# A change to a kernel

A Trainium2 kernel in raw Bass. Each change is traced through the code before it is run; then its result is given, and at the end why.

## The inputs

The reference program's inputs, by name, type and shape:

~~~text
x: float32 [16, 64, 256]
ctx_2048: float32 [16, 64, 256]
L0_xattn_w_in: float32 [192, 64]
L0_xattn_b_in: float32 [192]
L0_xattn_w_out: float32 [64, 64]
L0_xattn_b_out: float32 [64]
L0_xattn_w_ct: float32 [64, 64]
L0_xattn_b_ct: float32 [64]
L0_ffn_gate_w: float32 [8, 256]
L0_ffn_w1: float32 [8, 128, 256]
L0_ffn_w2: float32 [8, 256, 128]
L0_ffn_w3: float32 [8, 128, 256]
L0_ffn_ws1: float32 [128, 256]
L0_ffn_ws2: float32 [256, 128]
L0_ffn_ws3: float32 [128, 256]
~~~

## The kernel

This version passes the check below. Parts that the changes do not touch are left out, as marked.

~~~python
from contextlib import ExitStack
import concourse.bass as bass
from concourse import mybir
F32 = mybir.dt.float32
BF16 = mybir.dt.bfloat16
U32 = mybir.dt.uint32
ALU = mybir.AluOpType
ACT = mybir.ActivationFunctionType
P = 128
B, C, T = 16, 64, 256
PAIRS = B * C // P
HALVES = 4 * PAIRS
H, D = 8, 8
HG = 4
BAND = 64
W = P + BAND
NE, INTER = 8, 128
PARTS = 3
SPAN = PARTS * D
MROW = 96
EPS = 1e-5
NEG = -3.0e38
SLOTS = 5
LOADS = 3
TURNS = 2 * PARTS - 1
LOOP_LO, LOOP_HI = 2, PAIRS - 2
def experts_of(s):
    return [NE] if s == 0 else [2 * s - 2, 2 * s - 1]
class Link:
    def __init__(self, eng, sem):
        self.eng, self.sem, self.base, self.n = eng, sem, 0, 0
    def __call__(self, ins):
        self.n += 1
        ins.then_inc(self.sem, 1)
        return self.n
    def at(self, n=None):
        return self.base + (n or self.n)
    def enter(self, i, per):
        self.start, self.per = self.base + self.n, per
        self.base, self.n = (i - LOOP_LO) * per + self.start, 0
    def leave(self):
        assert self.n == self.per, f"{self.n} links in an iteration"
        self.base, self.n = self.start + (LOOP_HI - LOOP_LO) * self.per, 0
def build(nc, x, ctx_in, w_qk, b_qk, w_v, b_v, w_o, w_ct, b_ct, w_gate, w_1, w_3, w_2, out):
    with ExitStack() as st:
        def sb(name, shape, dt=F32):
            return st.enter_context(nc.sbuf_tensor(name, shape, dt))
        def ps(name, shape):
            return st.enter_context(nc.psum_tensor(name, shape, F32))
        def sem(name):
            return st.enter_context(nc.semaphore(name))
        s_ps = ps("s_ps", [P, 2, 512])
        st_ps = ps("st_ps", [P, 2, 512])
        h_ps = ps("h_ps", [P, 512])
        y_ps = ps("y_ps", [P, 512])
        pv_ps = ps("pv_ps", [P, 512])
        m_ps = ps("m_ps", [P, 512])
        q_dram = nc.dram_tensor("q_parts", (2, PARTS, D * H, T), BF16, kind="Internal").ap()
        k_dram = nc.dram_tensor("k_parts", (2, TURNS, D * H, T), BF16, kind="Internal").ap()
# ... lines 60 to 63 left out
        wo = sb("wo", [P, 2, C])
        wct = sb("wct", [P, P])
        bct = sb("bct", [P, 1])
        gw = sb("gw", [P, 2, NE])
        w1 = sb("w1", [P, 2, (NE + 1) * INTER])
        w3 = sb("w3", [P, 2, (NE + 1) * INTER])
        w2 = sb("w2", [P, NE + 1, T])
# ... lines 71 to 101 left out
        xn2 = sb("xn2", [P, T])
        xn2T = sb("xn2T", [P, 2, P])
        gT = sb("gT", [NE, P])
        gtop, gdif, gexp, gsum, grec = (sb("gtop", [P, 8]), sb("gdif", [P, NE]), sb("gexp", [P, NE]),
                                        sb("gsum", [P, 1]), sb("grec", [P, 1]))
        prob, ptop, pidx, pidf = sb("prob", [P, NE]), sb("ptop", [P, 8]), sb("pidx", [P, 8], U32), sb("pidf", [P, 2])
        pick, comb, combT, crow, cb = (sb("pick", [P, 2, NE]), sb("comb", [P, NE]), sb("combT", [NE, P]),
                                       sb("crow", [1, NE * P]), sb("cb", [P, NE * P]))
        th = sb("th", [P, 2 * P])
        u = sb("u", [P, 2, 2 * P])
        h3 = sb("h3", [P, 2, 2 * P])
        g = sb("g", [P, 2, 2 * P])
        gwt = sb("gwt", [P, 2, 2, P])
        res = sb("res", [P, T])
        NAMES = """x_in ctx_in w_qk_in w_v_in w_o_in w_ct_in w_gate_in w_ffn_in parts_out row_in crow_in out_done
            consts_ready head_ready mrest_ready mid_ready dup_ready x2k_ready zeros_ready ident_ready ks_ready
            ve1_ready rs1_ready xn_ready v_done vnext_ready v_ready qk_done part1_ready rest_ready part2_ready parts_ready
            s_done max_done mparts_ready mt_done mt_ready st_done exp_done band_done pv_done pv_read
            oT_ready o_done y_ready ct_done x2_ready ve2_ready rs2_ready xn2_ready xt_done xt_ready
            gt_done gt_ready g_done gdif_ready gexp_ready comb_ready combt_done combt_ready cb_ready
            up_done tanh_done silu_ready branch_ready hidden_ready gated_ready down_done res_ready
            dve_link pool_link held_sync held_pool held_vector held_tensor held_scalar""".split()
        S = {n: sem(n) for n in NAMES}
        loaded = [sem(f"loaded{j}") for j in range(4)]
        def at(r, value):
            i, low = r
            return value(i) if value(low) > 0 else 0
        def run(eng, body, link=None, per=0):
            for i in range(-1, LOOP_LO):
                body((i, i))
            with eng.Fori(LOOP_LO, LOOP_HI) as i:
                if link:
                    link.enter(i, per)
                body((i, LOOP_LO))
                if link:
                    link.leave()
            for i in range(LOOP_HI, PAIRS + 2):
                body((i, i))
        def has_half(k):
            return 0 <= k < HALVES
        def has_pair(p):
            return 0 <= p < PAIRS
        def buffer_free(o, s):
            return lambda i: SLOTS * (i + o) + {0: 0, 1: -1}.get(s, s - 1)
        block = st.enter_context(nc.Block())
        @block.sync
        def _(sp):
            sp.dma_start(xin[:, :], x[0:P, :]).then_inc(S["x_in"], 16)
            sp.dma_start(wqk[:, :, :], w_qk).then_inc(S["w_qk_in"], 16)
            sp.dma_start(bqk[:, :], b_qk).then_inc(S["w_qk_in"], 16)
            sp.dma_start(wv[:, :], w_v).then_inc(S["w_v_in"], 16)
            sp.dma_start(bv[:, :, :], b_v.to_broadcast([P, 2 * P])).then_inc(S["w_v_in"], 16)
            sp.dma_start(w1[:, :, :], w_1.rearrange("(c p) e -> p c e", p=P)).then_inc(S["w_ffn_in"], 16)
            def later_weights():
                sp.dma_start(wo[:, :, :], w_o).then_inc(S["w_o_in"], 16)
                sp.dma_start(wct[:, :], w_ct).then_inc(S["w_ct_in"], 16)
                sp.dma_start(bct[:, :], b_ct).then_inc(S["w_ct_in"], 16)
                sp.dma_start(gw[:, :, :], w_gate.rearrange("(c p) e -> p c e", p=P)).then_inc(S["w_gate_in"], 16)
                sp.dma_start(w3[:, :, :], w_3.rearrange("(c p) e -> p c e", p=P)).then_inc(S["w_ffn_in"], 16)
            def stacks(i, low, off):
                slot = off % 4
                b, hh = slot // 2, slot % 2
                pair = (i + off // 4, low + off // 4)
                sp.wait_ge(S["st_done"], at((i, low), lambda i: 4 * (4 * i + off - 4 + 1))).then_inc(S["held_sync"], 1)
                sp.wait_ge(S["parts_out"], at(pair, lambda p: 16 * 4 * (p + 1))).then_inc(S["held_sync"], 1)
                if pair[1] == 0:
                    sp.wait_ge(S["zeros_ready"], 2 + slot // 2)
                    sp.wait_ge(S["ks_ready"], 1 + slot // 2)
                for dst, src, turn in ((qs, q_dram, 0), (ks, k_dram, D)):
                    v0 = src[b].rearrange("a (d h) t -> (a d) (h t)", h=H)[0:SPAN, HG * hh * T:HG * (hh + 1) * T]
                    three = bass.AP(tensor=v0.tensor, offset=v0.offset, ap=[[turn * H * T, PARTS], [H * T, SPAN], [1, HG * T]])
                    sp.dma_start(dst[0:PARTS * SPAN, slot, :, :].rearrange("r h t -> r (h t)"), three).then_inc(loaded[slot], 16)
                sp.dma_start(qs[MROW:MROW + PARTS, slot, :, :], zrows[:, :].rearrange("a (h t) -> a h t", h=HG)).then_inc(loaded[slot], 16)
            def body(r):
                i, low = r
                for j in range(4):
                    klow = 4 * low + j
                    if j != 1 and has_half(klow + 3):
                        stacks(i, low, j + 3)
                    if j == 1 and has_pair(low + 2):
                        sp.wait_ge(S["xn_ready"], at(r, lambda i: i + 2)).then_inc(S["held_sync"], 1)
                        sp.dma_start(xin[:, :], x[bass.ds((i + 2) * P, P), :]).then_inc(S["x_in"], 16)
                    if has_half(klow + 1):
                        off = j + 1
                        slot, par = off % 4, off % 2
                        sp.wait_ge(S["mt_ready"], at(r, lambda i: 4 * i + off + 1)).then_inc(S["held_sync"], 1)
                        dst = qs[MROW:MROW + PARTS, slot, :, :].rearrange("a h (q t) -> a (h q) t", q=2)
                        sp.dma_start(dst, mt[:, par, :]).then_inc(S["row_in"], 16)
                    if j == 1 and has_half(klow + 3):
                        stacks(i, low, j + 3)
                    if j == 3 and low == -1:
                        later_weights()
                    if j == 1 and low == 0:
                        sp.dma_start(w2[:, :, :], w_2).then_inc(S["w_ffn_in"], 16)
                    if j == 2 and has_pair(low):
                        sp.wait_ge(S["x2_ready"], at(r, lambda i: i)).then_inc(S["held_sync"], 1)
                        sp.dma_start(ctx[:, :], ctx_in[bass.ds(i * P, P), :]).then_inc(S["ctx_in"], 16)
                        sp.dma_start(xres[:, :], x[bass.ds(i * P, P), :]).then_inc(S["ctx_in"], 16)
                    if j == 0 and has_pair(low + 1):
                        sp.wait_ge(S["parts_ready"], at(r, lambda i: i + 2)).then_inc(S["held_sync"], 1)
                        sp.wait_ge(S["dup_ready"], at(r, lambda i: i + 2)).then_inc(S["held_sync"], 1)
                        sp.wait_ge(loaded[3], at(r, lambda i: 16 * LOADS * (i + 1))).then_inc(S["held_sync"], 1)
                        for b in range(2):
                            for t, (dram, n) in enumerate(((q_dram, PARTS), (k_dram, TURNS))):
                                sp.dma_start(dram[b].rearrange("a r t -> r a t"),
                                             parts[C * b:C * b + C, t, 0:n, :]).then_inc(S["parts_out"], 16)
                    if j == 2 and has_pair(low - 2):
                        sp.wait_ge(S["res_ready"], at(r, lambda i: i - 1)).then_inc(S["held_sync"], 1)
                        sp.dma_start(out[bass.ds((i - 2) * P, P), :], res[:, :]).then_inc(S["out_done"], 16)
                    if j == 3 and has_pair(low - 1):
                        sp.wait_ge(S["combt_ready"], at(r, lambda i: i)).then_inc(S["held_sync"], 1)
                        sp.wait_ge(S["cb_ready"], at(r, lambda i: i - 1)).then_inc(S["held_sync"], 1)
                        sp.dma_start(crow[:, :].rearrange("a (e t) -> a e t", e=NE), combT[:, :]).then_inc(S["crow_in"], 16)
            run(sp, body)
            sp.wait_ge(S["out_done"], 16 * (PAIRS + 1))
        @block.scalar
        def _(act):
            def exp(r, j, n):
                i, low = r
                kt, g0 = n // 2, 2 * (n % 2)
                act.wait_ge(S["st_done"], at(r, lambda i: 4 * (4 * i + j) + n + 1))
                if n == 0:
                    act.wait_ge(S["pv_done"], at(r, lambda i: 4 * i + j - 1))
                act.activation(pt[:, j % 2, kt, g0:g0 + 2, :], st_ps[:, n % 2, 0:2 * W].rearrange("p (h w) -> p h w", h=2),
                               ACT.Exp, scale=float(D) ** -0.5).then_inc(S["exp_done"], 1)
            def max_rows(r, j):
                act.wait_ge(S["mt_done"], at(r, lambda i: 4 * i + j + 2))
                if has_half(4 * r[1] + j):
                    act.wait_ge(S["st_done"], at(r, lambda i: 4 * (4 * i + j) + 2))
                act.wait_ge(S["row_in"], at(r, lambda i: 16 * (4 * i + j)))
                act.copy(mt[:, (j + 1) % 2, :], st_ps[0:PARTS * 2 * HG, 1, 2 * W:]).then_inc(S["mt_ready"], 1)
            def tanh(r, o, s):
                n = len(experts_of(s)) * P
                act.wait_ge(S["up_done"], at(r, lambda i: SLOTS * (i + o) + s + 1))
                act.wait_ge(S["silu_ready"], at(r, lambda i: SLOTS * (i + o) + s))
                act.activation(th[:, 0:n], h_ps[:, 0:n], ACT.Tanh, scale=0.5).then_inc(S["tanh_done"], 1)
                act.wait_ge(S["hidden_ready"], at(r, buffer_free(o, s)))
                act.activation(h3[:, s % 2, 0:n], h_ps[:, 2 * P:2 * P + n], ACT.Identity, scale=0.5).then_inc(S["branch_ready"], 1)
            def body(r):
                i, low = r
                mid, tail, new = has_pair(low - 1), has_pair(low - 2), has_pair(low + 1)
                for j in range(4):
                    here = has_half(4 * low + j)
                    if here:
                        exp(r, j, 0)
                    if j == 0 and new:
                        act.wait_ge(S["qk_done"], at(r, lambda i: i + 2))
                        act.wait_ge(S["parts_out"], at(r, lambda i: 16 * 4 * (i + 1)))
                        for t in range(2):
                            act.activation(parts[:, t, 0, :], m_ps[:, T * t:T * t + T], ACT.Identity,
                                           bias=bqk[:, t:t + 1]).then_inc(S["part1_ready"], 1)
                    if has_half(4 * low + j + 1):
                        max_rows(r, j)
                    if here:
                        exp(r, j, 1)
                    if j == 0 and new:
                        act.wait_ge(S["rest_ready"], at(r, lambda i: i + 2))
                        act.copy(parts[:, :, 1, :], rest[:, :, :]).then_inc(S["part2_ready"], 1)
                    if j == 0 and new:
                        act.wait_ge(S["part2_ready"], at(r, lambda i: i + 2))
                        act.copy(parts[:, 1, PARTS:TURNS, :], parts[:, 1, 0:TURNS - PARTS, :]).then_inc(S["dup_ready"], 1)
                    if j == 0 and has_pair(low):
                        act.wait_ge(S["vnext_ready"], at(r, lambda i: i + 1))
                        act.wait_ge(S["pv_done"], at(r, lambda i: 4 * i))
                        act.copy(v[:, :, :, :, 0:D].rearrange("p a b h d -> p (a b h) d"),
                                 vnext[:, :, :].rearrange("p a (h d) -> p (a h) d", d=D)).then_inc(S["v_ready"], 1)
                    if j == 0 and tail:
                        tanh(r, -2, 3)
                    if j == 1 and tail:
                        tanh(r, -2, 4)
                    if j == 2 and mid:
                        act.wait_ge(S["xt_done"], at(r, lambda i: i))
                        act.wait_ge(S["up_done"], at(r, lambda i: SLOTS * (i - 1)))
                        act.copy(xn2T[:, :, :].rearrange("p c t -> p (c t)"), m_ps[:, 0:2 * P]).then_inc(S["xt_ready"], 1)
                    if here:
                        exp(r, j, 2)
                    if j == 3 and mid:
                        tanh(r, -1, 2)
                    if j == 2 and mid:
                        act.wait_ge(S["gt_done"], at(r, lambda i: i))
                        act.copy(gT[:, :], m_ps[0:NE, 0:P]).then_inc(S["gt_ready"], 1)
                        tanh(r, -1, 0)
                    if here:
                        exp(r, j, 3)
                    if j == 3 and mid:
                        act.wait_ge(S["combt_done"], at(r, lambda i: i))
                        act.wait_ge(S["crow_in"], at(r, lambda i: 16 * (i - 1)))
                        act.copy(combT[:, :], m_ps[0:NE, 0:P]).then_inc(S["combt_ready"], 1)
                    if j == 2 and mid:
                        act.wait_ge(S["x2_ready"], at(r, lambda i: i))
                        act.wait_ge(S["res_ready"], at(r, lambda i: i - 1))
                        act.copy(x2k[:, :], x2[:, :]).then_inc(S["x2k_ready"], 1)
                        act.wait_ge(S["gdif_ready"], at(r, lambda i: i))
                        act.activation(gexp[:, :], gdif[:, :], ACT.Exp, accum_out=gsum[:, :]).then_inc(S["gexp_ready"], 1)
                        tanh(r, -1, 1)
            run(act, body)
        @block.gpsimd
        def _(pool):
# ... lines 300 to 302 left out
            def zero_keys(half):
                two = slice(2 * half, 2 * half + 2)
                link(pool.memset(ks[:, two, :, :].rearrange("p a b c -> p (a b c)").bitcast(U32), 0))
                return lambda: pool.memset(ks[MROW:MROW + PARTS, two, :, :], -1.0).then_inc(S["ks_ready"], 1)
            def constants():
                link(pool.memset(ident[:, :], 0.0))
# ... lines 309 to 320 left out
            def normalize(r, p, n, src, ve, nm, rs, dst, used):
                pool.wait_ge(S[f"ve{n}_ready"], at(r, lambda i: i + p + 1))
                pool.tensor_tensor(rs[:, :], ve[:, :], mhalf[:, :], ALU.pow).then_inc(S[f"rs{n}_ready"], 1)
                pool.wait_ge(S[used], at(r, lambda i: i + p))
                pool.wait_ge(S[f"rs{n}_ready"], at(r, lambda i: i + p + 1)).then_inc(S["held_pool"], 1)
                pool.tensor_scalar(dst[:, :], src[:, :], nm[:, 0:1], rs[:, 0:1], ALU.add,
                                   ALU.mult).then_inc(S["xn_ready" if n == 1 else "xn2_ready"], 1)
            def band_cut(r, j, kt):
                pool.wait_ge(S["exp_done"], at(r, lambda i: 4 * (4 * i + j) + 2 * kt + 2)).then_inc(S["held_pool"], 1)
                edge = BAND * (1 + kt)
                low_side = pt[:, j % 2, kt, :, 0:edge]
                high_side = pt[:, j % 2, kt, :, edge:W]
                pool.affine_select(out=low_side, in_=low_side, compare_op=ALU.is_ge, fill=0.0,
                                   base=BAND - BAND * kt, pattern=[[0, HG], [1, edge]],
                                   channel_multiplier=-1).then_inc(S["band_done"], 1)
                pool.affine_select(out=high_side, in_=high_side, compare_op=ALU.is_ge, fill=0.0,
                                   base=BAND + BAND * kt - edge, pattern=[[0, HG], [-1, W - edge]],
                                   channel_multiplier=1).then_inc(S["band_done"], 1)
            def spread(r, o):
                pool.wait_ge(S["gated_ready"], at(r, lambda i: 4 * (i + o)))
                pool.wait_ge(S["crow_in"], at(r, lambda i: 16 * (i + o + 1))).then_inc(S["held_pool"], 1)
                pool.partition_broadcast(cb[:, :], crow[:, :], P).then_inc(S["cb_ready"], 1)
            def hidden(r, o, s):
                n = len(experts_of(s)) * P
                pool.wait_ge(S["silu_ready"], at(r, lambda i: SLOTS * (i + o) + s + 1))
                pool.wait_ge(S["branch_ready"], at(r, lambda i: SLOTS * (i + o) + s + 1))
                if s == 0:
                    pool.wait_ge(S["down_done"], at(r, lambda i: SLOTS * (i + o)))
                    dst = gwt[:, 0, 0, :]
                else:
                    pool.wait_ge(S["gated_ready"], at(r, lambda i: 4 * (i + o) + max(s - 2, 0)))
                    dst = g[:, s % 2, :]
                pool.tensor_tensor(dst, u[:, s % 2, 0:n], h3[:, s % 2, 0:n], ALU.mult).then_inc(S["hidden_ready"], 1)
            def weigh(r, o, s):
                e0 = experts_of(s)[0]
                if s == 1:
                    pool.wait_ge(S["cb_ready"], at(r, lambda i: i + o + 1))
                pool.wait_ge(S["hidden_ready"], at(r, lambda i: SLOTS * (i + o) + s + 1))
                if s > 1:
                    pool.wait_ge(S["down_done"], at(r, lambda i: SLOTS * (i + o) + s - 1))
                pool.tensor_tensor(gwt[:, s % 2, :, :].rearrange("p e t -> p (e t)"), g[:, s % 2, :],
                                   cb[:, e0 * P:(e0 + 2) * P], ALU.mult).then_inc(S["gated_ready"], 1)
            def body(r):
                i, low = r
                mid, tail = has_pair(low - 1), has_pair(low - 2)
                for j in range(4):
                    here = has_half(4 * low + j)
                    if j == 0 and low == -1:
                        minus = zero_keys(0)
                        normalize(r, 1, 1, xin, ve1, nm1, rs1, xn, "v_done")
                        constants()
                        pool.wait_ge(S["ident_ready"], 2)
                        minus()
                        pool.wait_ge(S["ks_ready"], 1)
                    if j == 0 and tail:
                        weigh(r, -2, 1)
                    if j == 1 and tail:
                        hidden(r, -2, 3)
                        weigh(r, -2, 3)
                    if j == 3 and mid:
                        hidden(r, -1, 1)
                    if here:
                        band_cut(r, j, 0)
                    if j == 0 and has_pair(low + 1):
                        pool.wait_ge(S["parts_out"], at(r, lambda i: 16 * 4 * (i + 1)))
                        pool.wait_ge(S["part2_ready"], at(r, lambda i: i + 2))
                        pool.tensor_tensor(parts[:, :, 2, :], rest[:, :, :], parts[:, :, 1, :],
                                           ALU.subtract).then_inc(S["parts_ready"], 1)
                    if j == 0 and low == -1:
                        minus = zero_keys(1)
                        pool.wait_ge(S["pool_link"], link.at())
                        minus()
                        pool.wait_ge(S["ks_ready"], 2)
                    if j == 0 and tail:
                        weigh(r, -2, 2)
                    if j == 1 and mid:
                        normalize(r, -1, 2, x2, ve2, nm2, rs2, xn2, "xt_done")
                    if j == 1 and tail:
                        hidden(r, -2, 4)
                        weigh(r, -2, 4)
                    if j == 2 and mid:
                        hidden(r, -1, 0)
                    if j == 3 and mid:
                        hidden(r, -1, 2)
                    if j == 2 and has_pair(low + 2):
                        normalize(r, 2, 1, xin, ve1, nm1, rs1, xn, "v_done")
                    if here:
                        band_cut(r, j, 1)
                    if j == 3 and mid:
                        spread(r, -1)
            run(pool, body)
        @block.vector
        def _(dve):
# ... lines 414 to 416 left out
            def zero_queries(half):
                two = slice(2 * half, 2 * half + 2)
                dve.memset(qs[:, two, :, :].rearrange("p a b c -> p (a b c)").bitcast(U32), 0).then_inc(S["zeros_ready"], 1)
            def norm_stats(src, stat, mv, ve, nm, ready):
                link(dve.bn_stats(stat[:, :], src[:, :]))
                dve.wait_ge(S["dve_link"], link.at()).then_inc(S["held_vector"], 1)
                link(dve.bn_aggr(mv[:, :], stat[:, :]))
                dve.wait_ge(S["dve_link"], link.at())
                dve.tensor_scalar(nm[:, :], mv[:, 0:1], -1.0, None, ALU.mult)
                dve.tensor_scalar(ve[:, :], mv[:, 1:2], EPS, None, ALU.add).then_inc(S[ready], 1)
            def row_max(r, j, n):
                qt = n // 2
                dve.wait_ge(S["s_done"], at(r, lambda i: 4 * (4 * i + j + 2) + n + 1)).then_inc(S["held_vector"], 1)
                for hd in range(2):
                    col = 2 * (2 * (n % 2) + hd) + qt
                    ins = dve.tensor_tensor_reduce(masked[:, 2 * n + hd, :], s_ps[:, n % 2, W * hd:W * hd + W], band[:, qt, :], 1.0, NEG,
                                                   ALU.add, ALU.max, mx[:, j % 2, col:col + 1])
                ins.then_inc(S["max_done"], 1)
            def max_head(r, j):
                dve.wait_ge(S["mt_done"], at(r, lambda i: 4 * i + j + 1))
                dve.wait_ge(S["max_done"], at(r, lambda i: 4 * (4 * i + j + 3)))
                dve.tensor_copy(mparts[:, j % 2, 0, :], mx[:, j % 2, :]).then_inc(S["head_ready"], 1)
            def max_part(r, j, step):
# ... lines 440 to 450 left out
            def divide_turn(r, b, p):
                dve.wait_ge(S["pv_done"], at(r, lambda i: 4 * (i + p) + 2 * b + 2))
                dve.transpose(o1[:, :, :].rearrange("p a b -> p (a b)"), pv_ps[:, :]).then_inc(S["pv_read"], 1)
            def divide_recip(r, b, p):
                dve.wait_ge(S["pv_read"], at(r, lambda i: 2 * (i + p) + b + 1))
                link(dve.reciprocal(rden[:, :], o1[:, :, D]))
            def divide(r, b, p):
                link(dve.tensor_tensor(o2[:, :, 0:D], o1[:, :, 0:D], rden[:, :].unsqueeze(2).to_broadcast([P, 16, D]), ALU.mult))
            def divide_back(r, b, p):
                dve.wait_ge(S["o_done"], at(r, lambda i: i + p))
                dve.transpose(oT[:, b, :], o2[:, :, :].rearrange("p a b -> p (a b)")).then_inc(S["oT_ready"], 1)
            def silu(r, o, s):
                n = len(experts_of(s)) * P
                dve.wait_ge(S["branch_ready"], at(r, lambda i: SLOTS * (i + o) + s + 1))
                dve.wait_ge(S["hidden_ready"], at(r, buffer_free(o, s)))
                dve.scalar_tensor_tensor(out=u[:, s % 2, 0:n], in0=th[:, 0:n], scalar=1.0, in1=h_ps[:, 0:n],
                                         op0=ALU.add, op1=ALU.mult).then_inc(S["silu_ready"], 1)
            def first_rest(r):
                dve.wait_ge(S["part1_ready"], at(r, lambda i: 2 * (i + 2)))
                dve.wait_ge(S["parts_ready"], at(r, lambda i: i + 1))
                for t in range(2):
                    ins = dve.scalar_tensor_tensor(out=rest[:, t, :], in0=m_ps[:, T * t:T * t + T],
                                                   scalar=bqk[:, t:t + 1], in1=parts[:, t, 0, :],
                                                   op0=ALU.add, op1=ALU.subtract)
                ins.then_inc(S["rest_ready"], 1)
            def next_v(r):
                if r[1] == -1:
                    dve.wait_ge(S["w_v_in"], 32)
                dve.wait_ge(S["v_done"], at(r, lambda i: i + 2))
                dve.wait_ge(S["v_ready"], at(r, lambda i: i + 1))
                dve.tensor_tensor(vnext[:, :, :].rearrange("p a d -> p (a d)"), m_ps[:, 0:2 * P],
                                  bv[:, :, :].rearrange("p a d -> p (a d)"), ALU.add).then_inc(S["vnext_ready"], 1)
            def gate(r):
                dve.wait_ge(S["ctx_in"], at(r, lambda i: 32 * i))
                dve.wait_ge(S["ct_done"], at(r, lambda i: i - 1))
                dve.wait_ge(S["o_done"], at(r, lambda i: i))
                dve.scalar_tensor_tensor(out=y[:, :], in0=m_ps[:, 0:T], scalar=0.0, in1=ctx[:, :],
                                         op0=ALU.max, op1=ALU.mult).then_inc(S["y_ready"], 1)
            def residual(r):
                if r[1] == 1:
                    dve.wait_ge(S["w_ct_in"], 32)
                dve.wait_ge(S["x2k_ready"], at(r, lambda i: i - 1))
                dve.wait_ge(S["xn2_ready"], at(r, lambda i: i - 1))
                dve.wait_ge(S["ct_done"], at(r, lambda i: i))
                dve.scalar_tensor_tensor(out=x2[:, :], in0=m_ps[:, 0:T], scalar=bct[:, 0:1], in1=xres[:, :],
                                         op0=ALU.add, op1=ALU.add).then_inc(S["x2_ready"], 1)
                dve.wait_ge(S["x2_ready"], at(r, lambda i: i))
                norm_stats(x2, stat2, mv2, ve2, nm2, "ve2_ready")
            def result(r):
                dve.wait_ge(S["x2k_ready"], at(r, lambda i: i - 1))
                dve.wait_ge(S["out_done"], at(r, lambda i: 16 * (i - 1)))
                dve.wait_ge(S["down_done"], at(r, lambda i: SLOTS * (i - 1)))
                dve.tensor_tensor(res[:, :], y_ps[:, 0:T], x2k[:, :], ALU.add).then_inc(S["res_ready"], 1)
            def body(r):
                i, low = r
                mid, tail, new = has_pair(low - 1), has_pair(low - 2), has_pair(low + 1)
                for j in range(4):
                    ahead = has_half(4 * low + j + 2)
# ... lines 509 to 517 left out
                        dve.memset(o2[:, :, :], 1.0).then_inc(S["consts_ready"], 1)
                        for e in range(NE):
                            dve.memset(iota8[:, e:e + 1], float(e)).then_inc(S["consts_ready"], 1)
                        dve.wait_ge(S["w_qk_in"], 32)
                    if j == 0 and ahead:
                        row_max(r, j, 1)
                    if j == 0 and new:
                        first_rest(r)
                    if j == 3 and mid:
                        dve.wait_ge(S["gexp_ready"], at(r, lambda i: i))
                        link(dve.reciprocal(grec[:, :], gsum[:, :]))
                        rec_at = link.n
                        silu(r, -1, 1)
                    if j == 0 and ends:
                        divide_turn(r, b, p)
                    if j == 3 and mid:
                        dve.wait_ge(S["dve_link"], link.at(rec_at))
                        link(dve.tensor_scalar(prob[:, :], gexp[:, :], grec[:, 0:1], None, ALU.mult))
                        prob_at = link.n
                    if j != 0 and ahead:
                        row_max(r, j, 1)
                    if j == 3 and mid:
                        dve.wait_ge(S["dve_link"], link.at(prob_at)).then_inc(S["held_vector"], 1)
                        link(dve.max(ptop[:, :], prob[:, :]))
                        top_at = link.n
# ... lines 543 to 561 left out
                    if j == 3 and mid:
                        dve.wait_ge(S["dve_link"], link.at(float_at))
                        for n in range(2):
                            link(dve.tensor_scalar(pick[:, n, :], iota8[:, :], pidf[:, n:n + 1], ptop[:, n:n + 1],
                                                   ALU.is_equal, ALU.mult))
                        pick_at = link.n
                    if ahead:
                        row_max(r, j, 3)
                    if j == 3 and mid:
                        dve.wait_ge(S["dve_link"], link.at(pick_at))
                        dve.wait_ge(S["combt_done"], at(r, lambda i: i - 1))
                        dve.tensor_tensor(comb[:, :], pick[:, 0, :], pick[:, 1, :], ALU.add).then_inc(S["comb_ready"], 1)
                    if j == 1 and mid:
                        residual(r)
                    if ahead:
                        max_head(r, j)
                    if ahead:
                        max_part(r, j, 0)
                    if ends:
                        dve.wait_ge(S["dve_link"], link.at(divided))
                        divide_back(r, b, p)
                    if ahead:
                        max_part(r, j, 1)
                    if ahead:
                        max_part(r, j, 2)
                    if j == 0 and tail:
                        silu(r, -2, 3)
                    if j == 2 and mid:
                        silu(r, -1, 0)
                    if j == 2 and has_pair(low):
                        divide_turn(r, 0, 0)
# ... lines 593 to 599 left out
                    if j == 0 and low == -1:
                        zero_queries(1)
                        dve.wait_ge(S["ident_ready"], 2)
                    if j == 1 and tail:
                        silu(r, -2, 4)
                    if j == 2 and tail:
                        result(r)
                    if j == 2 and mid:
# ... lines 608 to 612 left out
                    if j == 3 and mid:
                        silu(r, -1, 2)
            run(dve, body, link, DVE_LINKS)
        @block.tensor
        def _(pe):
            def scores(r, j, n):
                slot, qt, g0 = (j + 2) % 4, n // 2, 2 * (n % 2)
                if n == 0:
                    pe.wait_ge(loaded[slot], at(r, lambda i: 16 * LOADS * (i + (j + 2) // 4 + 1)))
                pe.wait_ge(S["max_done"], at(r, lambda i: 4 * (4 * i + j + 2) + n - 1))
                for hd in range(2):
                    ins = pe.matmul(s_ps[:, n % 2, W * hd:W * hd + W], qs[:, slot, g0 + hd, P * qt:P * qt + P],
                                    ks[:, slot, g0 + hd, BAND * qt:BAND * qt + W], start=True, stop=True)
                ins.then_inc(S["s_done"], 1)
            def scores_t(r, j, n):
                kt, g0 = n // 2, 2 * (n % 2)
                if n == 0:
                    pe.wait_ge(S["row_in"], at(r, lambda i: 16 * (4 * i + j + 1)))
                pe.wait_ge(S["exp_done"], at(r, lambda i: 4 * (4 * i + j) + n - 1))
                if n == 3 and has_half(4 * r[1] + j + 1):
                    pe.wait_ge(S["mt_ready"], at(r, lambda i: 4 * i + j + 2))
                for hd in range(2):
                    ins = pe.matmul(st_ps[:, n % 2, W * hd:W * hd + W], ks[:, j, g0 + hd, P * kt:P * kt + P],
                                    qs[:, j, g0 + hd, BAND * kt:BAND * kt + W], start=True, stop=True)
                ins.then_inc(S["st_done"], 1)
            def turn_max(r, j):
                pe.wait_ge(S["exp_done"], at(r, lambda i: 4 * (4 * i + j)))
                pe.wait_ge(S["mt_ready"], at(r, lambda i: 4 * i + j + 1))
                if r[1] == -1:
                    pe.wait_ge(S["ident_ready"], 2)
                pe.wait_ge(S["mparts_ready"], at(r, lambda i: 4 * i + j + 2))
                pe.matmul(st_ps[0:PARTS * 2 * HG, 1, 2 * W:], mparts[:, (j + 1) % 2, :, :].rearrange("p a b -> p (a b)"), identb[:, :],
                          start=True, stop=True).then_inc(S["mt_done"], 1)
            def probs_v(r, j, kt):
# ... lines 647 to 649 left out
                if kt == 0:
                    pe.wait_ge(S["v_ready"], at(r, lambda i: i + (j + 3) // 4))
                    if hh == 0:
                        pe.wait_ge(S["pv_read"], at(r, lambda i: (4 * i + j - 1) // 2 if isinstance(i, int) else 2 * i + (j - 1) // 2))
                for gq in range(HG):
                    ins = pe.matmul(pv_ps[32 * gq:32 * gq + 32, T * hh + BAND * kt:T * hh + BAND * kt + W],
                                    v[:, kt, b, HG * hh + gq, :], pt[:, (j - 1) % 2, kt, gq, :],
                                    start=(kt == 0), stop=(kt == 1), skip_group_check=True)
                if kt == 1:
                    ins.then_inc(S["pv_done"], 1)
            def up(r, o, s):
                es = experts_of(s)
                pe.wait_ge(S["silu_ready"], at(r, lambda i: SLOTS * (i + o) + s))
                pe.wait_ge(S["branch_ready"], at(r, lambda i: SLOTS * (i + o) + s))
                if s == 0:
                    pe.wait_ge(S["xt_ready"], at(r, lambda i: i + o + 1))
                    if r[1] + o == 0:
                        pe.wait_ge(S["w_ffn_in"], 48)
                for t, w in enumerate((w1, w3)):
                    for n, e in enumerate(es):
                        c0 = (2 * t + n) * P
                        for c in range(2):
                            ins = pe.matmul(h_ps[:, c0:c0 + P], w[:, c, e * INTER:(e + 1) * INTER], xn2T[:, c, :],
                                            start=(c == 0), stop=(c == 1))
                ins.then_inc(S["up_done"], 1)
            def down(r, o, s):
                es = experts_of(s)
                if s == 0:
                    pe.wait_ge(S["hidden_ready"], at(r, lambda i: SLOTS * (i + o) + 1))
                    pe.wait_ge(S["res_ready"], at(r, lambda i: i + o))
                else:
                    pe.wait_ge(S["gated_ready"], at(r, lambda i: 4 * (i + o) + s))
                for n, e in enumerate(es):
                    ins = pe.matmul(y_ps[:, 0:T], gwt[:, s % 2, n, :], w2[:, e, :],
                                    start=(s == 0), stop=(s == SLOTS - 1 and n == 1))
                ins.then_inc(S["down_done"], 1)
            def qk(r):
                pe.wait_ge(S["combt_ready"], at(r, lambda i: i - 1))
                if r[1] == -1:
                    pe.wait_ge(S["w_qk_in"], 32)
                pe.wait_ge(S["xn_ready"], at(r, lambda i: i + 2))
                for t in range(2):
                    ins = pe.matmul(m_ps[:, T * t:T * t + T], wqk[:, t, :], xn[:, :], start=True, stop=True)
                ins.then_inc(S["qk_done"], 1)
            def project_v(r):
                pe.wait_ge(S["part1_ready"], at(r, lambda i: 2 * (i + 2)))
                pe.wait_ge(S["rest_ready"], at(r, lambda i: i + 2))
                if r[1] == -1:
                    pe.wait_ge(S["w_v_in"], 32)
                for kt in range(2):
                    ins = pe.matmul(m_ps[:, P * kt:P * kt + P], xn[:, P * kt:P * kt + P], wv[:, :], start=True, stop=True)
                ins.then_inc(S["v_done"], 1)
            def project_o(r):
                pe.wait_ge(S["vnext_ready"], at(r, lambda i: min(i + 2, PAIRS) if isinstance(i, int) else i + 2))
                if r[1] == 1:
                    pe.wait_ge(S["w_o_in"], 16)
                pe.wait_ge(S["oT_ready"], at(r, lambda i: 2 * i))
                for b in range(2):
                    for hh in range(2):
                        ins = pe.matmul(m_ps[C * b:C * b + C, 0:T], wo[:, hh, :], oT[:, b, T * hh:T * hh + T],
                                        start=(hh == 0), stop=(hh == 1))
                ins.then_inc(S["o_done"], 1)
            def project_ct(r):
                if r[1] == 1:
                    pe.wait_ge(S["w_ct_in"], 32)
                pe.wait_ge(S["y_ready"], at(r, lambda i: i))
                pe.matmul(m_ps[:, 0:T], wct[:, :], y[:, :], start=True, stop=True).then_inc(S["ct_done"], 1)
            def turn_x(r):
                pe.wait_ge(S["x2_ready"], at(r, lambda i: i))
                pe.wait_ge(S["xn2_ready"], at(r, lambda i: i))
                for c in range(2):
                    ins = pe.transpose(m_ps[:, P * c:P * c + P], xn2[:, P * c:P * c + P], ident[:, :])
                ins.then_inc(S["xt_done"], 1)
            def logits(r):
                if r[1] == 1:
                    pe.wait_ge(S["w_gate_in"], 16)
                pe.wait_ge(S["xt_ready"], at(r, lambda i: i))
                for c in range(2):
                    ins = pe.matmul(m_ps[0:NE, 0:P], gw[:, c, :], xn2T[:, c, :], start=(c == 0), stop=(c == 1))
                ins.then_inc(S["gt_done"], 1)
            def turn_logits(r):
                pe.wait_ge(S["gt_ready"], at(r, lambda i: i)).then_inc(S["held_tensor"], 1)
                pe.transpose(m_ps[:, 0:NE], gT[:, :], ident[0:NE, 0:NE]).then_inc(S["g_done"], 1)
            def turn_comb(r):
                pe.wait_ge(S["gdif_ready"], at(r, lambda i: i))
                pe.wait_ge(S["comb_ready"], at(r, lambda i: i))
                pe.transpose(m_ps[0:NE, 0:P], comb[:, :], ident[:, :]).then_inc(S["combt_done"], 1)
            def body(r):
                i, low = r
                mid, tail, new = has_pair(low - 1), has_pair(low - 2), has_pair(low + 1)
                for j in range(4):
                    here, ahead, rows, back = (has_half(4 * low + j + d) for d in (0, 2, 1, -1))
                    def s(n):
                        if ahead:
                            scores(r, j, n)
                    def t(n):
                        if n == 1 and rows:
                            turn_max(r, j)
                        if here:
                            scores_t(r, j, n)
                    def pv(*kts):
                        if back:
                            for kt in kts:
                                probs_v(r, j, kt)
                    t(0)
                    s(0)
                    if j == 0:
                        if new:
                            qk(r)
                        s(1)
                        t(1)
                        s(2)
                        pv(0, 1)
                        s(3)
                        if tail:
                            up(r, -2, 3)
                        t(2)
                        t(3)
                        if new:
                            project_v(r)
                        if tail:
                            down(r, -2, 1)
                    if j == 1:
                        s(1)
                        t(1)
                        s(2)
                        if mid:
                            project_o(r)
                        pv(0, 1)
                        s(3)
                        if mid:
                            project_ct(r)
                        if tail:
                            down(r, -2, 2)
                            up(r, -2, 4)
                        t(2)
                        t(3)
                        if tail:
                            down(r, -2, 3)
                    if j == 2:
                        s(1)
                        t(1)
                        s(2)
                        if mid:
                            turn_x(r)
                        t(2)
                        s(3)
                        if mid:
                            logits(r)
                            up(r, -1, 0)
                        pv(0, 1)
                        if tail:
                            down(r, -2, 4)
                        if mid:
                            turn_logits(r)
                        t(3)
                        if mid:
                            up(r, -1, 1)
                    if j == 3:
                        if mid:
                            down(r, -1, 0)
                        s(1)
                        t(1)
# ... lines 813 to 816 left out
                        if mid:
                            up(r, -1, 2)
                        t(3)
                        if mid:
                            turn_comb(r)
            run(pe, body)
DVE_LINKS = 16
_IN = ["x", "ctx_in", "w_qk", "b_qk", "w_v", "b_v", "w_o", "w_ct", "b_ct", "w_gate", "w_1", "w_3", "w_2"]
def kernel(x, ctx_2048, L0_xattn_w_in, L0_xattn_b_in, L0_xattn_w_out, L0_xattn_b_out, L0_xattn_w_ct, L0_xattn_b_ct,
# ... lines 826 to 831 left out
    def twice(m):
        z = np.zeros_like(m)
        return np.block([[m, z], [z, m]])
    q_k = w_in[:2 * C].reshape(2, H, D, C).transpose(0, 3, 2, 1).reshape(2, C, C)
    b_qk = b_in[:2 * C].reshape(2, H, D).transpose(2, 1, 0).reshape(C, 2)
    w_o = np.zeros((HG, 32, 2, C), w_in.dtype)
    w_o[:, :D] = a["L0_xattn_w_out"].T.reshape(2, HG, D, C).transpose(1, 2, 0, 3)
    w_o[0, D, 0] = a["L0_xattn_b_out"]
    ins = {
        "x": a["x"].reshape(B * C, T), "ctx_in": a["ctx_2048"].reshape(B * C, T),
        "w_qk": np.stack([twice(q_k[0]), twice(q_k[1])], axis=1), "b_qk": np.concatenate([b_qk, b_qk]),
        "w_v": twice(w_in[2 * C:].T), "b_v": np.tile(b_in[2 * C:], 4).reshape(1, 2 * P),
        "w_o": w_o.reshape(P, 2, C),
        "w_ct": twice(a["L0_xattn_w_ct"]), "b_ct": np.tile(a["L0_xattn_b_ct"], 2).reshape(P, 1),
        "w_gate": a["L0_ffn_gate_w"].T,
        "w_1": np.concatenate([a["L0_ffn_w1"].transpose(2, 0, 1).reshape(T, NE * INTER), a["L0_ffn_ws1"].T], axis=1),
        "w_3": np.concatenate([a["L0_ffn_w3"].transpose(2, 0, 1).reshape(T, NE * INTER), a["L0_ffn_ws3"].T], axis=1),
        "w_2": np.concatenate([a["L0_ffn_w2"].transpose(2, 0, 1), a["L0_ffn_ws2"].T[:, None]], axis=1),
    }
    nc = bacc.Bacc("TRN2", target_bir_lowering=False, num_devices=1)
    arrays, args = {}, []
    for name in _IN:
        t = np.ascontiguousarray(ins[name])
        arrays[f"in_{name}"] = t
        args.append(nc.dram_tensor(f"in_{name}", t.shape, mybir.dt.from_np(t.dtype), kind="ExternalInput").ap())
    args.append(nc.dram_tensor("out_0", (B * C, T), F32, kind="ExternalOutput").ap())
# ... lines 858 to 861 left out
~~~

## The check

Each version is built for the chip and then run in the instruction-level simulator with its race detector on. The run must end, and the outputs must be finite and agree with the reference within bounds. A version can fail by a data race, a semaphore race, a deadlock, NaN or inf, wrong values, a read of memory that it has not written, or a refusal by the build. The simulator fills memory that was never written with NaN and refuses most reads of bytes that still belong to an earlier tile.

## Change 1, to the kernel above

~~~diff
--- before.py
+++ after.py
@@ -141,6 +141,8 @@
             return 0 <= k < HALVES
         def has_pair(p):
             return 0 <= p < PAIRS
+        def h_bank(r, o, s):
+            return s_ps[:, 0, :] if r[1] + o == PAIRS - 1 and s % 2 else h_ps[:, :]
         def buffer_free(o, s):
             return lambda i: SLOTS * (i + o) + {0: 0, 1: -1}.get(s, s - 1)
         block = st.enter_context(nc.Block())
@@ -152,12 +154,11 @@
             sp.dma_start(wv[:, :], w_v).then_inc(S["w_v_in"], 16)
             sp.dma_start(bv[:, :, :], b_v.to_broadcast([P, 2 * P])).then_inc(S["w_v_in"], 16)
             sp.dma_start(w1[:, :, :], w_1.rearrange("(c p) e -> p c e", p=P)).then_inc(S["w_ffn_in"], 16)
-            def later_weights():
-                sp.dma_start(wo[:, :, :], w_o).then_inc(S["w_o_in"], 16)
-                sp.dma_start(wct[:, :], w_ct).then_inc(S["w_ct_in"], 16)
-                sp.dma_start(bct[:, :], b_ct).then_inc(S["w_ct_in"], 16)
-                sp.dma_start(gw[:, :, :], w_gate.rearrange("(c p) e -> p c e", p=P)).then_inc(S["w_gate_in"], 16)
-                sp.dma_start(w3[:, :, :], w_3.rearrange("(c p) e -> p c e", p=P)).then_inc(S["w_ffn_in"], 16)
+            sp.dma_start(wo[:, :, :], w_o).then_inc(S["w_o_in"], 16)
+            sp.dma_start(wct[:, :], w_ct).then_inc(S["w_ct_in"], 16)
+            sp.dma_start(bct[:, :], b_ct).then_inc(S["w_ct_in"], 16)
+            sp.dma_start(gw[:, :, :], w_gate.rearrange("(c p) e -> p c e", p=P)).then_inc(S["w_gate_in"], 16)
+            sp.dma_start(w3[:, :, :], w_3.rearrange("(c p) e -> p c e", p=P)).then_inc(S["w_ffn_in"], 16)
             def stacks(i, low, off):
                 slot = off % 4
                 b, hh = slot // 2, slot % 2
@@ -189,10 +190,9 @@
                         sp.dma_start(dst, mt[:, par, :]).then_inc(S["row_in"], 16)
                     if j == 1 and has_half(klow + 3):
                         stacks(i, low, j + 3)
-                    if j == 3 and low == -1:
-                        later_weights()
-                    if j == 1 and low == 0:
-                        sp.dma_start(w2[:, :, :], w_2).then_inc(S["w_ffn_in"], 16)
+                    if j < 3 and low == 0:
+                        third = slice(3 * j, 3 * j + 3)
+                        sp.dma_start(w2[:, third, :], w_2[:, third, :]).then_inc(S["w_ffn_in"], 16)
                     if j == 2 and has_pair(low):
                         sp.wait_ge(S["x2_ready"], at(r, lambda i: i)).then_inc(S["held_sync"], 1)
                         sp.dma_start(ctx[:, :], ctx_in[bass.ds(i * P, P), :]).then_inc(S["ctx_in"], 16)
@@ -234,9 +234,10 @@
                 n = len(experts_of(s)) * P
                 act.wait_ge(S["up_done"], at(r, lambda i: SLOTS * (i + o) + s + 1))
                 act.wait_ge(S["silu_ready"], at(r, lambda i: SLOTS * (i + o) + s))
-                act.activation(th[:, 0:n], h_ps[:, 0:n], ACT.Tanh, scale=0.5).then_inc(S["tanh_done"], 1)
+                h = h_bank(r, o, s)
+                act.activation(th[:, 0:n], h[:, 0:n], ACT.Tanh, scale=0.5).then_inc(S["tanh_done"], 1)
                 act.wait_ge(S["hidden_ready"], at(r, buffer_free(o, s)))
-                act.activation(h3[:, s % 2, 0:n], h_ps[:, 2 * P:2 * P + n], ACT.Identity, scale=0.5).then_inc(S["branch_ready"], 1)
+                act.activation(h3[:, s % 2, 0:n], h[:, 2 * P:2 * P + n], ACT.Identity, scale=0.5).then_inc(S["branch_ready"], 1)
             def body(r):
                 i, low = r
                 mid, tail, new = has_pair(low - 1), has_pair(low - 2), has_pair(low + 1)
@@ -463,7 +464,7 @@
                 n = len(experts_of(s)) * P
                 dve.wait_ge(S["branch_ready"], at(r, lambda i: SLOTS * (i + o) + s + 1))
                 dve.wait_ge(S["hidden_ready"], at(r, buffer_free(o, s)))
-                dve.scalar_tensor_tensor(out=u[:, s % 2, 0:n], in0=th[:, 0:n], scalar=1.0, in1=h_ps[:, 0:n],
+                dve.scalar_tensor_tensor(out=u[:, s % 2, 0:n], in0=th[:, 0:n], scalar=1.0, in1=h_bank(r, o, s)[:, 0:n],
                                          op0=ALU.add, op1=ALU.mult).then_inc(S["silu_ready"], 1)
             def first_rest(r):
                 dve.wait_ge(S["part1_ready"], at(r, lambda i: 2 * (i + 2)))
@@ -527,7 +528,8 @@
                         dve.wait_ge(S["gexp_ready"], at(r, lambda i: i))
                         link(dve.reciprocal(grec[:, :], gsum[:, :]))
                         rec_at = link.n
-                        silu(r, -1, 1)
+                        if low != PAIRS:
+                            silu(r, -1, 1)
                     if j == 0 and ends:
                         divide_turn(r, b, p)
                     if j == 3 and mid:
@@ -571,6 +573,8 @@
                         dve.wait_ge(S["dve_link"], link.at(pick_at))
                         dve.wait_ge(S["combt_done"], at(r, lambda i: i - 1))
                         dve.tensor_tensor(comb[:, :], pick[:, 0, :], pick[:, 1, :], ALU.add).then_inc(S["comb_ready"], 1)
+                        if low == PAIRS:
+                            silu(r, -1, 1)
                     if j == 1 and mid:
                         residual(r)
                     if ahead:
@@ -659,17 +663,23 @@
                     ins.then_inc(S["pv_done"], 1)
             def up(r, o, s):
                 es = experts_of(s)
-                pe.wait_ge(S["silu_ready"], at(r, lambda i: SLOTS * (i + o) + s))
-                pe.wait_ge(S["branch_ready"], at(r, lambda i: SLOTS * (i + o) + s))
+                h = h_bank(r, o, s)
+                if r[1] + o == PAIRS - 1 and s > 0:
+                    pe.wait_ge(S["max_done"], 4 * HALVES)
+                    pe.wait_ge(S["silu_ready"], at(r, lambda i: SLOTS * (i + o) + s - 1))
+                    pe.wait_ge(S["branch_ready"], at(r, lambda i: SLOTS * (i + o) + s - 1))
+                else:
+                    pe.wait_ge(S["silu_ready"], at(r, lambda i: SLOTS * (i + o) + s))
+                    pe.wait_ge(S["branch_ready"], at(r, lambda i: SLOTS * (i + o) + s))
                 if s == 0:
                     pe.wait_ge(S["xt_ready"], at(r, lambda i: i + o + 1))
                     if r[1] + o == 0:
-                        pe.wait_ge(S["w_ffn_in"], 48)
+                        pe.wait_ge(S["w_ffn_in"], 16 * 5)
                 for t, w in enumerate((w1, w3)):
                     for n, e in enumerate(es):
                         c0 = (2 * t + n) * P
                         for c in range(2):
-                            ins = pe.matmul(h_ps[:, c0:c0 + P], w[:, c, e * INTER:(e + 1) * INTER], xn2T[:, c, :],
+                            ins = pe.matmul(h[:, c0:c0 + P], w[:, c, e * INTER:(e + 1) * INTER], xn2T[:, c, :],
                                             start=(c == 0), stop=(c == 1))
                 ins.then_inc(S["up_done"], 1)
             def down(r, o, s):
@@ -737,6 +747,7 @@
             def body(r):
                 i, low = r
                 mid, tail, new = has_pair(low - 1), has_pair(low - 2), has_pair(low + 1)
+                last, final = low == PAIRS, low == PAIRS + 1
                 for j in range(4):
                     here, ahead, rows, back = (has_half(4 * low + j + d) for d in (0, 2, 1, -1))
                     def s(n):
@@ -767,7 +778,9 @@
                         t(3)
                         if new:
                             project_v(r)
-                        if tail:
+                        if final:
+                            up(r, -2, 4)
+                        if tail and not last:
                             down(r, -2, 1)
                     if j == 1:
                         s(1)
@@ -779,12 +792,15 @@
                         s(3)
                         if mid:
                             project_ct(r)
+                        if last:
+                            down(r, -2, 1)
                         if tail:
                             down(r, -2, 2)
+                        if tail and not final:
                             up(r, -2, 4)
                         t(2)
                         t(3)
-                        if tail:
+                        if tail and not last:
                             down(r, -2, 3)
                     if j == 2:
                         s(1)
@@ -792,6 +808,8 @@
                         s(2)
                         if mid:
                             turn_x(r)
+                        if last:
+                            down(r, -2, 3)
                         t(2)
                         s(3)
                         if mid:
~~~

### Trace

1. Hunks, in order.
- `h_bank(r, o, s)`: new. It returns `s_ps[:, 0, :]` for odd `s` of pair `PAIRS - 1`, else `h_ps[:, :]`.
- sync preamble: the five loads of `later_weights` (`wo`, `wct`, `bct`, `gw`, `w3`) are issued at once.
- sync body: the `later_weights` call goes. `w2` is loaded in three slices at `low == 0`, j = 0, 1, 2, on `w_ffn_in`.
- `tanh` and `silu`: the PSUM read goes through `h_bank`.
- vector body: `silu(r, -1, 1)` moves behind `comb` when `low == PAIRS`.
- `up`: new waits on `max_done`, `silu_ready` and `branch_ready` for the last pair; the `w_ffn_in` count becomes 80; it writes through `h`.
- tensor body: `last`, `final`. `down(-2, 1)` and `down(-2, 3)` move later at `low == PAIRS`; `up(-2, 4)` moves earlier at `low == PAIRS + 1`.

2. Constants. `PAIRS` = 16*64/128 = 8 and `HALVES` = 32. Bodies run at low = -1, 0, 1, the loop with low = 2 for i = 2..5, then low = 6, 7, 8, 9. So `last` is low 8 and `final` is low 9. `r[1] + o == 7` holds for low 8 with o = -1 (s = 0, 1, 2) and low 9 with o = -2 (s = 3, 4). Inside the loop r[1] + o is 0 or 1, so no special branch is taken there.

3. Weights. `w_ffn_in` receives 16 from `w1`, 16 from `w3` and 3*16 from `w2`: 80 = `16 * 5`. Slices 0:3, 3:6, 6:9 cover `NE + 1` = 9 entries, and `w_2` is (128, 9, 256), so shapes agree. Could 80 be met with one load still in flight? No: 80 is the full total, so every increment must have arrived. The Trainium skill's DMA page says the full count means all data landed. The wait is made in `up` at low 1, before any `down`, and SP issues the slices at low 0. The moved loads keep their semaphores and totals (16 for `w_o_in`, 32 for `w_ct_in`, 16 for `w_gate_in`), and nothing earlier wrote or read those buffers in the printed lines.

4. Operand legality. `s_ps` is `[P, 2, 512]` fp32, so `s_ps[:, 0, :]` is one whole 2 KiB bank with 512 columns. `up` writes columns 0..511 in four groups of 128, each with start at c = 0 and stop at c = 1. A later group's start clears bits only after the earlier group has both its matmuls, so nothing is lost. The readers are ScalarE and VectorE, both allowed in PSUM, and `silu` has one PSUM input.

5. Is bank 0 of `s_ps` still used by the scores when `up(-1, 1)` writes it? `scores` needs `has_half(4 * low + j + 2)`: the last is half 31, at low 7, j = 1. Its reads by `row_max` end with `max_done`, four per half from half 0 (low -1, j = 2): 4*32 = 128. The wait `pe.wait_ge(S["max_done"], 4 * HALVES)` asks for exactly that, so the last DVE read comes first. It is reachable, since all 128 increments belong to bodies before low 8.

6. Bank reuse inside the last pair, with base 35. `up(s)` for s > 0 waits for `silu_ready` and `branch_ready` at 35 + s - 1, which is the count after slot s - 2.
- s = 0: full wait of 35, so pair 6's slot 4 has left `h_ps`.
- s = 1: 35, bank `s_ps`, covered by step 5.
- s = 2: 36, so slot 0 has been read from `h_ps`.
- s = 3: 37, so slot 1 has been read from `s_ps`.
- s = 4: 38, so slot 2 has been read from `h_ps`.

`branch_ready` comes behind the Tanh in ScalarE's order, and that queue is strict FIFO by the Trainium skill's PSUM page. A PE write against a reader of the other parity now falls in another bank. No collision remains.

7. Single buffers with the looser `up`. `th` is one buffer: `tanh(s)` still waits for `silu_ready` 35 + s before writing, so the prior `silu` has read it. `h3` and `u` alternate under `buffer_free`, unchanged. `xn2T` is overwritten only after `up_done` reaches `SLOTS * (i - 1)`, and pair 7 is the last writer. `up_done` grows in slot order because PE issues slots 0 to 4 in order.

8. The moved `silu(r, -1, 1)` at low 8: can DVE block? The chain `grec`, `prob`, `ptop`, `pick`, `comb` needs `gexp_ready` 8, which ScalarE posts in j = 2 before `tanh(1)`, and `combt_done` 7 from the previous pair. Then `silu(1)` needs `branch_ready` 37 from `tanh(1)`, which needs `up_done` 37 and `silu_ready` 36. None needs `silu(1)`. ScalarE's `tanh(2)` waits for `silu_ready` 37, after `comb`, while PE reaches `turn_comb` after `up(2)`, which needs only 36. `combT` is copied after `tanh(2)`, then `crow`, then `spread`; Pool's `hidden(1)` and `hidden(2)` before `spread` need `silu_ready` 37 and 38, neither depending on `crow`. No cycle. The order 0, 1, 2 of `silu` holds, as slot 2 ends j = 3. `silu` adds no `link`, so link counts stay.

9. The moved `down` calls at low 8 (pair 6, base 30). PE order: `up(3)` in j = 0; `project_o`, `project_ct`, `down(1)`, `down(2)`, `up(4)` in j = 1; `turn_x`, `down(3)`, `logits`, `up(-1, 0)`, `down(4)` in j = 2. Slots run 1, 2, 3, 4, so the accumulation in `y_ps` and the `down_done` meaning stay.

Can `project_ct` hang behind a Pool step that wants `down(1)`? Pool's `weigh(3)` waits for `down_done` 32, i.e. `down(1)`. `project_o` and `project_ct` need `oT_ready` and `y_ready` from DVE, whose earlier `silu(-2, 3)` needs `hidden_ready` 32, posted at low 7. Neither needs `weigh(3)`.

After `down(1)`, `weigh(3)` runs, then `normalize` of x2, giving `xn2_ready` 8 for `turn_x`; `down(3)` after it needs `gated_ready` 27, which precedes that normalize on Pool. `weigh(4)` needs `down_done` 33, `down(2)`, issued before `up(4)`. `down(4)` needs 28. All progress. `result` waits for 35 and `down(-1, 0)` for `res_ready` 7, as before.

10. Low 9. PE issues `up(3)` (counts 37), `up(4)` (38), then `down(1)`, `down(2)`, `down(3)`, `down(4)`. `silu(2)` ends low 8 on DVE with `branch_ready` 38 and `hidden_ready` 36, so `up(4)` does not depend on a `down` queued behind it. `tanh(3)` needs 39 of `up_done`, `silu_ready` 38 and `hidden_ready` 37, all available. Pool's `weigh(3)` and `weigh(4)` need `down(1)` and `down(2)`, which need `gated_ready` 29 and 30 only. The last `result` asks for 40, matching five slots of eight pairs.

11. Left-out lines: parts of the tensor j = 3 body, `probs_v`, `max_part` and the DVE chain are not printed; no printed line makes any of them touch `s_ps` late.

12. Forecast: the version passes. The riskiest new access is `up(-1, 1)` writing `s_ps` bank 0, ordered by `pe.wait_ge(S["max_done"], 4 * HALVES)`; the next is `up(s)` reusing a bank two slots later, closed by the s - 1 counts. Doubt remains only for the unprinted lines.

Verdict before the run: it passes the check (chance of passing: 90 in 100).

### Result

The version failed with a data race.

~~~text
PsumBankConflict: PSUM bank conflict (core 0): PE WRITE(m_ps) and the earlier Activation READ(m_ps) both use PSUM bank 7, partitions 0-31, and nothing orders them: the earlier instruction is Activation instruction #301 and engine PE is only synchronized with Activation instructions through #300.
Prior Instruction I-915 : ACT TensorCopy wait:S[crow_in]>=96 out=[dt.float32@combT_set:[[128, 8], [1, 128]]] in=[dt.float32@m_ps_set:[[512, 8], [1, 128]]]  update:S[combt_ready]++1
Current Instruction I-3812 :  PE Matmult wait:S[oT_ready]>=16 out=[dt.float32@m_ps_set:[[512, 64], [1, 256]]] in=[dt.float32@oT_set:[[1024, 128], [1, 256]], dt.float32@wo_set:[[128, 128], [1, 64]]] start_tensor_calc=True stop_tensor_calc=False tile_size=(128, 64) tile_position=(0, 0) 
~~~

## Trying a fix

The PE write waits `oT_ready` 16 = 2 * 8, so it is `project_o` at low 8. The ACT read waits `crow_in` 96 = 16 * (7 - 1), so it is the `combT` copy at low 7, whose increment makes `combt_ready` 7. `qk` waits on `combt_ready`, but it is absent once `new` is false. Before the change, `down(r, -2, 1)` in j = 0 gave the order: `gated_ready` 25 follows `cb_ready` 7, `crow_in` 112 and `combt_ready` 7. `if tail and not last:` moves that call behind `project_o` at low 8. `up(r, -2, 3)` only needs `branch_ready` 33, which precedes the copy. A repair must put `combt_ready` 7 before the write. A wait in `project_o` does so and keeps the moved call. At low 7 `down` still comes first, and low 9 has no `m_ps` write.

~~~diff
--- before.py
+++ after.py
@@ -714,4 +714,6 @@
                 if r[1] == 1:
                     pe.wait_ge(S["w_o_in"], 16)
+                if r[1] == PAIRS:
+                    pe.wait_ge(S["combt_ready"], PAIRS - 1)
                 pe.wait_ge(S["oT_ready"], at(r, lambda i: 2 * i))
                 for b in range(2):
~~~

The seventh `combt_ready` increment is attached to the reported copy, so PE cannot write `m_ps` before that read ends. The copy needs `combt_done` 7 from low 7 and `crow_in` 96, neither behind `project_o` of low 8, so the wait adds no cycle. No link count changes. Later `m_ps` writes follow on PE. The remaining risk is another order that the moved `down` or looser `up` waits supplied, perhaps in left-out lines; the printed buffers show none. Chance of passing: 88 in 100.

The patched version passed the check.

The run confirms the order that the wait on `combt_ready` supplies; the patched version was not run on a chip. The patch cures the fault and keeps every moved call. It rules out only the overlap of `project_o` at low 8 with the `combT` copy of low 7, which is the fault itself. "only needs `branch_ready` 33" is false: `up(r, -2, 3)` also waits for `silu_ready` 33, which does not follow the copy either.

## Why change 1 failed

The rule, from the PSUM page of the Trainium skill: accesses of two engines to one PSUM bank and quadrant must be ordered. Before the change, `qk` gave that order at low 2 to 6, and the `gated_ready` wait of `down(r, -2, 1)` at low 7 and 8, where `qk` is absent.

On a chip an overlap would raise `PSUM_COLLISION`, and an early write would corrupt `combT`; how often is not run.

The trace in hindsight. Step 9 went wrong. It takes the moved `down(1)` and says of `project_o` and `project_ct` only that they "need `oT_ready` and `y_ready` from DVE", asking whether anything hangs. It kept the order in `y_ps` and the meaning of `down_done`, but did not list what else the `gated_ready` wait that left j = 0 protected. No step asked who last read `m_ps` before `project_o` at low 8.

Step 6's "No collision remains" holds only for `h_ps` and `s_ps`, the banks it examined. Step 3's 80 on `w_ffn_in`, step 5's 128 on `max_done` and step 6's slot counts hold. Step 12 ranked only the reuse of `s_ps` and `h_ps` as risk, so its forecast of a pass was wrong. The patched version passes with one wait more.

To carry over. When an instruction with a wait moves later on its engine's queue, follow that wait's chain back and check whether any access that now comes before it on the queue, here the first write to a shared PSUM bank in an iteration without `qk`, relied on it.
